# A change to a kernel

A Trainium2 kernel in raw Bass. Each change is traced through the code before it is run; then its result is given, and at the end why.

## The inputs

The reference program's inputs, by name, type and shape:

~~~text
L0_attn_x: float32 [8, 512, 256]
L0_attn_w_down_q: float32 [128, 256]
L0_attn_w_down_kv: float32 [128, 256]
L0_attn_w_up_q: float32 [1024, 128]
L0_attn_w_up_k: float32 [1024, 128]
L0_attn_w_up_v: float32 [1024, 128]
L0_attn_w_out: float32 [256, 1024]
L0_attn_ln_scale: float32 [256]
L0_attn_ln_bias: float32 [256]
L0_ffn_w1: float32 [1024, 256]
L0_ffn_b1: float32 [1024]
L0_ffn_w2: float32 [256, 1024]
L0_ffn_b2: float32 [256]
L1_attn_Wq: float32 [256, 256]
L1_attn_Wk: float32 [256, 256]
L1_attn_Wv: float32 [256, 256]
L1_attn_Wo: float32 [256, 256]
L1_ffn_Wg: float32 [256, 8]
L1_ffn_bg: float32 [8]
L1_ffn_W1: float32 [8, 256, 1024]
L1_ffn_b1: float32 [8, 1024]
L1_ffn_W2: float32 [8, 1024, 256]
L1_ffn_b2: float32 [8, 256]
~~~

## The kernel

This version passes the check below. Parts that the changes do not touch are left out, as marked.

~~~python
from contextlib import ExitStack
import numpy as np
import concourse.bass as bass
from concourse import mybir
F32 = mybir.dt.float32
F32R = mybir.dt.float32r
ALU = mybir.AluOpType
ACT = mybir.ActivationFunctionType
AX = mybir.AxisListType
P = 128
B, S, D = 8, 512, 256
T = B * S
NT = S // P
KC = D // P
# ... lines 15 to 34 left out
PE, DVE, ACTE, POOL = range(WORKERS)
class Stage:
# ... lines 37 to 41 left out
    def sb(self, name, shape, dt=F32):
        return self.ctx.enter_context(self.nc.sbuf_tensor(f"{self.name}_{name}", shape, dt))
    def bank(self, name, shape=(P, 512)):
        return self.ctx.enter_context(self.nc.psum_tensor(f"{self.name}_{name}", list(shape), F32))
    def lasting(self, name):
        return self.ctx.enter_context(self.nc.semaphore(f"{self.name}_{name}"))
# ... lines 48 to 92 left out
def stage_f(nc, x, w1_rows, w1_t, w2_t, b1, b2, wd_t, ln_sb, ident_d, part, latents, wq_t, wk_t, wv_t, rope_c, rope_s, first):
    with ExitStack() as ctx:
        st = Stage(nc, ctx, "f")
        sb, bank = st.sb, st.bank
# ... lines 97 to 137 left out
        with ExitStack() as early:
            def raw(name, shape):
                return early.enter_context(nc.sbuf_tensor(f"f_{name}", shape, F32))
# ... lines 141 to 570 left out
def stage_a(nc, spent, wo_t, neg_blocks_d, one_row_d, part, latents, inverses, x1, l1_wq, first, ahead):
    with ExitStack() as ctx:
# ... lines 573 to 684 left out
        with nc.Block() as block:
# ... lines 686 to 749 left out
            def _(pe):
# ... lines 751 to 777 left out
                def scores(u, t):
                    pair, done = begin("max", u, t)
                    pe.wait_ge(qk_hi_done, u + 1)
                    for h in range(2):
                        rows = slice(64 * h, 64 * h + 64)
                        last = nc.tensor.matmul(pair[:, h, :], qk_hi[rows, u % RQ, 0, t * P:(t + 1) * P],
                                                qk_hi[rows, u % RQ, 1, :], start=True, stop=True)
                    last.then_inc(done, 1)
# ... lines 786 to 792 left out
                def shifted(u, t):
# ... lines 794 to 804 left out
                    if t == 0:
                        if u + 1 < UNITS:
                            scores(u + 1, 0)
# ... lines 808 to 870 left out
                for t in range(NT):
                    scores(0, t)
                transpose_maxima(0)
                for u in range(UNITS):
# ... lines 875 to 877 left out
                    if u + 1 < UNITS:
                        scores(u + 1, 1)
# ... lines 880 to 886 left out
                    if u + 1 < UNITS:
                        scores(u + 1, 2)
# ... lines 889 to 893 left out
                    if u + 1 < UNITS:
                        scores(u + 1, 3)
# ... lines 896 to 1103 left out
NC1 = KC
VG = D + NE
CL = 32
def stage_b(nc, wq_t, wk_t, wvg_t, wo_t, bg, own2_d, causal_d, blocks_d, before_d, ident_d,
            lower_d, ids_d, starts_d, thresholds_d, weights, x1, out, dens, invs, rows, first, ahead, dispatch):
    with ExitStack() as ctx:
# ... lines 1110 to 1115 left out
        before = sb("before", [P, NE, NE])
# ... lines 1117 to 1130 left out
        ex = sb("ex", [P, NC1, S])
        qT = sb("qT", [P, 2, NC1, S])
        kT = sb("kT", [P, 2, NC1, S])
# ... lines 1134 to 1136 left out
        a = dispatch.scores
        state = sb("state", [P, NT - 1, NC1, 8, CL])
        part = sb("part", [P, NC1, 8, CL])
# ... lines 1140 to 1171 left out
        pS = st.bank("pS", (P, NC1, 8, CL))
# ... lines 1173 to 1189 left out
        masked = sem("masked")
# ... lines 1191 to 1220 left out
        def number_slot(b, t):
            for c in range(NC1):
                if t < 3:
                    number("xqk"[t], b, c)
            if t == 3:
                for i in range(NT):
                    number("v", b, i)
                for c in range(NC1):
# ... lines 1229 to 1266 left out
        with nc.Block() as block:
            @block.sync
            def _(sp):
# ... lines 1270 to 1287 left out
                        for i in range(2):
                            sp.dma_start(inv_rows[32 * j + 16 * i:32 * j + 16 * i + 16, :, :],
                                         invs[b % 2, j:j + 1, :].rearrange("j (c i q) -> j c i q", i=2, q=S)[:, :, i, :]
                                         .to_broadcast([16, 2, S])).then_inc(inv_in, 16)
                def first_rows():
                    sp.wait_ge(padded, 16 * (NE + 1))
                    sp.wait_ge(padded_late, 32)
                    for i in range(RM):
                        sp.wait_ge(sent[i], 32 * NT * ((B - 1 - i) // RM + 1))
                    wait_read(sp, "x", RM * ((B - 1) // RM), NC1 - 1)
                    sp.dma_start(ahead.xm[:, 0:TB, :], rows[0:TILE, :].rearrange("(t p) d -> p t d", p=P)).then_inc(rows_in, 16)
                def store(b):
                    wait_read(sp, "out", b, NT - 1)
                    sp.dma_start(tokens(out, b), x_t[b % RX][:, :, :]).then_inc(stored[b % RX], 16)
                for n in "kv":
                    sp.dma_start(raw[n][:], names[n][0]).then_inc(raw_in[n], 16)
                load(1)
                later = ((own2, own2_d), (causal, causal_d), (blocks, blocks_d), (before, before_d), (bg_row, bg), (wo, wo_t),
                         (lower, lower_d), (ids, ids_d), (starts, starts_d), (thresholds, thresholds_d))
                for dst, src in later:
                    sp.dma_start(dst[:], src).then_inc(loaded, 16)
                sp.dma_start(dispatch.raw[:], weights[0:P, :]).then_inc(dispatched, 16)
                for b in range(B):
                    if b + 2 < B:
                        load(b + 2)
                    if b >= 1:
                        invert(b - 1)
                        if b < LAST:
                            store(b - 1)
                sp.wait_ge(counted, 6)
                sp.dma_start(out[T:T + TILE, :].rearrange("(t p) d -> p t d", p=P), pad[:, :, 0:D]).then_inc(padded, 16)
                for e in range(3):
                    end_expert(sp, e)
                store(LAST - 1)
                first_rows()
                store(LAST)
                sp.wait_ge(dispatched, 16)
                sp.wait_ge(rows_in, 16)
                for i in range(RX):
                    sp.wait_ge(stored[i], 16 * B // RX)
            @block.tensor
            def _(pe):
                def begin(*what):
                    n = rounds[what]
                    if n >= 2:
                        pe.wait_ge(round_read[n % 2], n // 2)
                    return pG[n % 2], round_done[n % 2]
                def transpose_x(b, c):
                    bank, done = begin("x", b, c)
                    pe.wait_ge(ln_step, LN_ALL * (b + 1))
                    for t in range(NT):
                        last = nc.tensor.transpose(bank[:, t * P:(t + 1) * P], xm[b % RM][:, t, c * P:(c + 1) * P], ident[:])
                    last.then_inc(done, 1)
                def project(w, b, out_c):
                    bank, done = begin(w, b, out_c)
                    wait_read(pe, "x", b, NC1 - 1)
                    for c in range(KC):
                        cols = slice(c * D + out_c * P, c * D + (out_c + 1) * P)
                        last = product(nc, bank[:], w_hi[w][:, cols], w_lo[w][:, cols], xT_hi[:, c, :], xT_lo[:, c, :],
                                       c == 0, c == KC - 1)
                    last.then_inc(done, 1)
                def values(b, t):
                    bank, done = begin("v", b, t)
                    ts = slice(t * P, (t + 1) * P)
                    for c in range(KC):
                        cols = slice(c * VG, (c + 1) * VG)
                        last = product(nc, bank[:, 0:VG], xT_hi[:, c, ts], xT_lo[:, c, ts], w_hi["v"][:, cols],
                                       w_lo["v"][:, cols], c == 0, c == KC - 1)
                    last.then_inc(done, 1)
                def transpose_k(b, c):
                    bank, done = begin("k_nat", b, c)
                    wait_read(pe, "k", b, c)
                    for t in range(NT - 1):
                        last = nc.tensor.transpose(bank[:, t * P:(t + 1) * P], kT[:, b % 2, c, t * P:(t + 1) * P], ident[:])
                    last.then_inc(done, 1)
                def scores(b, t):
                    n = NT * b + t
                    ts = slice(t * P, (t + 1) * P)
                    for c in range(NC1):
                        if t == 0:
# ... lines 1368 to 1374 stand in the diff
                                                    kT[rows, b % 2, c, ts], q_own[rows, b % 2, c, :, ts],
                                                    start=True, stop=True)
                    last.then_inc(a_done, 1)
                def from_state(b, t):
                    n = NT * b + t
                    if t == 1:
                        pe.wait_ge(state_out, (NT - 1) * b + 1)
                    else:
                        pe.wait_ge(state_sum, (NT - 2) * b + t - 1)
                    pe.wait_ge(o_out, n)
                    for g in range(4):
                        for j in range(4):
                            nc.tensor.matmul(pO[32 * j:32 * j + 32, g, :], state[:, t - 1, g // 2, 2 * j + g % 2, :],
                                             qT[:, b % 2, g // 2, t * P:(t + 1) * P], start=(g == 0), stop=False)
                def update_state(b, t):
                    n = (NT - 1) * b + t
                    if t == 0:
                        for c in range(NC1):
                            wait_read(pe, "k_nat", b, c)
                        wait_read(pe, "v", b, NT - 1)
                    if n >= 1:
                        pe.wait_ge(state_out, n)
                    for c in range(NC1):
                        last = nc.tensor.matmul(pS[:, c, :, :], k_nat[:, b % 2, t, c * P:(c + 1) * P],
                                                v[:, b % 2, t, 8 * c:8 * c + 8, :], start=(c == 0),
                                                stop=(c == NC1 - 1))
                    last.then_inc(state_done, 1)
                def weigh(b, t):
                    n = NT * b + t
                    if t == 0:
                        wait_read(pe, "v", b, NT - 1)
                        if n >= 1:
                            pe.wait_ge(o_out, n)
                    for g in range(4):
                        if not g % 2:
                            pe.wait_ge(masked, NC1 * n + g // 2 + 1)
                        for j in range(4):
                            last = nc.tensor.matmul(pO[32 * j:32 * j + 32, g, :],
                                                    v[:, b % 2, t, 8 * (g // 2) + 2 * j + g % 2, :],
                                                    a[:, n % 2, j, g // 2, g % 2, :],
                                                    start=(t == 0 and g == 0), stop=(g == 3))
                    last.then_inc(o_done, 1)
                def project_out(b, t):
                    bank, done = begin("out", b, t)
                    if b == LAST:
                        wait_read(pe, "back", b, t)
                    else:
                        pe.wait_ge(norm_done, NT * b + t + 1)
                    for c in range(KC):
                        mine = o_back[:, t % 2, c, :] if b == LAST else o[:, b % 2, 2 * c, t * P:(t + 1) * P]
                        last = nc.tensor.matmul(bank[:, 0:D], mine, wo[:, c, :], start=(c == 0), stop=(c == KC - 1))
                    last.then_inc(done, 1)
                def turn(t):
                    bank, done = begin("turn", LAST, t)
                    pe.wait_ge(o_out, NT * LAST + t + 1)
                    for g in range(4):
                        last = nc.tensor.transpose(bank[:, g * P:(g + 1) * P], o[:, LAST % 2, g, t * P:(t + 1) * P], ident[:])
                    last.then_inc(done, 1)
                def turn_back(t):
                    bank, done = begin("back", LAST, t)
                    wait_read(pe, "turn", LAST, t)
                    for c in range(KC):
                        last = nc.tensor.transpose(bank[:, c * P:(c + 1) * P], o_own[:, t % 2, c * P:(c + 1) * P], ident[:])
                    last.then_inc(done, 1)
                def by_tokens(what, t):
                    if what == "turn":
                        turn(t)
                    elif what == "back":
                        turn_back(t)
                    elif what == "above":
                        project_out(LAST - 1, t)
                    else:
                        project_out(LAST, t)
                def rank(b):
                    bank, done = begin("rank", b)
                    pe.wait_ge(prior_step, (NT + 1) * (b + 1))
                    nc.tensor.matmul(bank[:, 0:NT * NE], lower[:], sel[:], start=True, stop=False)
                    nc.tensor.matmul(bank[:, 0:NT * NE], ones[:], prior[:, 0:NT, :], start=False, stop=True)
                    nc.tensor.matmul(bank[:, NT * NE:(NT + 1) * NE], ones[:], prior[:, NT, :], start=True,
                                     stop=True).then_inc(done, 1)
                def make(b, t):
                    for c in range(NC1):
                        if t == 0:
                            transpose_x(b, c)
                        elif t < 3:
                            project("xqk"[t], b, c)
                    if t == 3:
                        for i in range(NT):
                            values(b, i)
                        for c in range(NC1):
                            transpose_k(b, c)
                for t in range(NT):
                    if t >= 1:
# ... lines 1468 to 1480 stand in the diff
                            rank(b)
# ... lines 1482 to 1487 stand in the diff
                for what, i in end_rounds:
                    by_tokens(what, i)
            @block.vector
            def _(dve):
                def norm_variance(b):
                    dve.wait_ge(x_in[b % RX], 16 * (b // RX + (b % RX > 0)))
                    for t in range(NT):
                        nc.vector.bn_stats(stats[:, t, :], x_t[b % RX][:, t, :]).then_inc(ln_step, 1)
                    dve.wait_ge(ln_step, LN_ALL * b + NT)
                    for t in range(NT):
                        nc.vector.bn_aggr(mean_var[:, t, :], stats[:, t, :]).then_inc(ln_step, 1)
                    dve.wait_ge(ln_step, LN_ALL * b + 2 * NT)
                    nc.vector.tensor_scalar(small[:, 0, :], mean_var[:, :, 1], EPS, None, ALU.add).then_inc(ln_step, 1)
                def norm(b):
                    if b >= RM:
                        dve.wait_ge(sent[b % RM], 32 * NT * (b // RM))
                        wait_read(dve, "x", b - RM, NC1 - 1)
                    std, rstd, shift = (small[:, i, :] for i in (1, 2, 3))
                    dve.wait_ge(root, b + 1)
                    nc.vector.reciprocal(rstd, std).then_inc(ln_step, 1)
                    dve.wait_ge(ln_step, LN_ALL * b + 2 * NT + 2)
                    nc.vector.scalar_tensor_tensor(out=shift, in0=mean_var[:, :, 0], scalar=-1.0, in1=rstd,
                                                   op0=ALU.mult, op1=ALU.mult).then_inc(ln_step, 1)
                    dve.wait_ge(ln_step, LN_ALL * b + 2 * NT + 3)
                    for t in range(NT):
                        nc.vector.tensor_scalar(xm[b % RM][:, t, 0:D], x_t[b % RX][:, t, :], rstd[:, t:t + 1],
                                                shift[:, t:t + 1], ALU.mult, ALU.add).then_inc(ln_step, 1)
                def x_low(b, c):
                    bank, read = wait_filled(dve, "x", b, c)
                    dve.wait_ge(xT_hi_done, NC1 * b + c + 1)
                    nc.vector.tensor_tensor(xT_lo[:, c, :], bank[:], xT_hi[:, c, :], ALU.subtract).then_inc(read, 1)
                def feature(w, b, c):
                    bank, read = wait_filled(dve, w, b, c)
                    dve.wait_ge(ex_done, 2 * NC1 * b + NC1 * (w == "k") + c + 1)
                    if b >= 2:
                        dve.wait_ge(o_done, NT * (b - 1))
                    nc.vector.scalar_tensor_tensor(out=(qT if w == "q" else kT)[:, b % 2, c, :], in0=bank[:], scalar=0.0,
                                                   in1=ex[:, c, :], op0=ALU.max, op1=ALU.add).then_inc(read, 1)
                def mask(b, t):
                    n = NT * b + t
                    if n >= 2:
                        dve.wait_ge(o_done, n - 1)
                    dve.wait_ge(a_done, n + 1)
                    for c in range(NC1):
                        nc.vector.tensor_tensor(a[:, n % 2, :, c, :, :],
                                                pA[:, :, 2 * P * c:2 * P * (c + 1)].rearrange("p i (o q) -> p i o q", q=P),
                                                causal[:].unsqueeze(1).unsqueeze(1).to_broadcast([P, 4, 2, P]),
                                                ALU.mult).then_inc(masked, 1)
                def take_state(b, t):
                    n = (NT - 1) * b + t
                    dve.wait_ge(state_done, n + 1)
                    if t == 0 and b >= 1:
                        dve.wait_ge(o_done, NT * (b - 1) + 2)
                        dve.wait_ge(state_sum, (NT - 2) * (b - 1) + 1)
                    if t == 1 and b >= 1:
                        dve.wait_ge(state_sum, (NT - 2) * b)
                    if t == 2:
                        dve.wait_ge(state_sum, (NT - 2) * b + 1)
                    nc.vector.tensor_tensor(part[:] if t else state[:, 0, :, :, :], pS[:],
                                            blocks[:].unsqueeze(1).to_broadcast([P, NC1, 8, CL]),
                                            ALU.mult).then_inc(state_out, 1)
                def invert(b):
                    dve.wait_ge(den_in, 16 * (b + 1))
                    nc.vector.tensor_scalar(den[:], den[:], 1e-6, None, ALU.max).then_inc(inv_step, 1)
                    dve.wait_ge(inv_step, 2 * b + 1)
                    nc.vector.reciprocal(den[:], den[:]).then_inc(inv_step, 1)
                def normalise_own(t):
                    bank, read = wait_filled(dve, "turn", LAST, t)
                    if t >= 2:
                        wait_filled(dve, "back", LAST, t - 2)
                    inv = inv_own[:, t % 2, :]
                    nc.vector.tensor_scalar(inv, bank[:, DE:S:CL], 1e-6, None, ALU.max).then_inc(own_step, 1)
                    dve.wait_ge(own_step, 2 * t + 1)
                    nc.vector.reciprocal(inv, inv).then_inc(own_step, 1)
                    dve.wait_ge(own_step, 2 * t + 2)
                    for c in range(KC):
                        last = nc.vector.tensor_tensor(
                            o_own[:, t % 2, c * P:(c + 1) * P].rearrange("p (j i d) -> p i j d", i=2, d=DE),
                            bank[:, 2 * c * P:2 * (c + 1) * P].rearrange("p (i j e) -> p i j e", i=2, e=CL)[:, :, :, 0:DE],
                            inv[:, 8 * c:8 * c + 8].rearrange("p (i j) -> p i j", i=2).unsqueeze(3).to_broadcast([P, 2, 4, DE]),
# ... lines 1568 to 1627 left out
                def make(b, t):
                    for c in range(NC1):
# ... lines 1630 to 1692 left out
            def _(act):
# ... lines 1694 to 1701 left out
                def exponential(w, b, c):
                    bank, _ = wait_filled(act, w, b, c)
                    n = 2 * NC1 * b + NC1 * (w == "k") + c
# ... lines 1705 to 1738 left out
                def make(b, t):
                    for c in range(NC1):
# ... lines 1741 to 1744 left out
                    if t == 3:
                        for i in range(NT):
                            values(b, i)
                        for c in range(NC1):
# ... lines 1749 to 1792 left out
            def _(pool):
# ... lines 1794 to 1799 left out
                def own_queries(b):
                    for c in range(NC1):
# ... lines 1802 to 2197 left out
class First:
    def __init__(self, nc, ctx):
        def sb(name, shape, dt=F32):
            return ctx.enter_context(nc.sbuf_tensor(f"first_{name}", shape, dt))
# ... lines 2202 to 2205 left out
class Ahead:
    def __init__(self, nc, ctx, first):
        def sb(name, shape):
            return ctx.enter_context(nc.sbuf_tensor(f"ahead_{name}", shape, F32))
# ... lines 2210 to 2212 left out
class Dispatch:
    def __init__(self, nc, ctx):
        def sb(name, shape, dt=F32):
            return ctx.enter_context(nc.sbuf_tensor(f"d_{name}", shape, dt))
# ... lines 2217 to 2220 left out
        with ExitStack() as early:
            self.scores = early.enter_context(nc.sbuf_tensor("d_scores", [P, 2, 4, NC1, 2, P], F32))
            self.own = early.enter_context(nc.sbuf_tensor("d_own", [P, 2, NC1, 2, S], F32))
# ... lines 2224 to 2251 left out
~~~

## The check

Each version is built for the chip and then run in the instruction-level simulator with its race detector on. The run must end, and the outputs must be finite and agree with the reference within bounds. A version can fail by a data race, a semaphore race, a deadlock, NaN or inf, wrong values, a read of memory that it has not written, or a refusal by the build. The simulator fills memory that was never written with NaN and refuses most reads of bytes that still belong to an earlier tile.

## Change 1, to the kernel above

~~~diff
--- before.py
+++ after.py
@@ -1368,7 +1368,7 @@
                             wait_read(pe, "k", b, c)
                             pe.wait_ge(q_own_done, 2 * (NC1 * b + c + 1))
                         if n >= 1:
-                            pe.wait_ge(masked, NC1 * n)
+                            pe.wait_ge(masked, NC1 * (n - 1) + c + 1)
                         for i in range(4):
                             rows = slice(32 * i, 32 * i + 32)
                             last = nc.tensor.matmul(pA[:, i, 2 * P * c:2 * P * (c + 1)].rearrange("p (o q) -> p o q", o=2),
@@ -1468,13 +1468,13 @@
                         pe.wait_ge(w_lo_done, t)
                     make(0, t)
                 pe.wait_ge(loaded, 16 * LATER)
+                scores(0, 0)
                 for b in range(B):
                     for t in range(NT):
-                        scores(b, t)
+                        if t < NT - 1:
+                            update_state(b, t)
                         if t >= 1:
                             from_state(b, t)
-                        if t < NT - 1:
-                            update_state(b, t)
                         if b + 1 < B:
                             make(b + 1, t)
                         if t == rank_at(b):
@@ -1482,6 +1482,8 @@
                         if b == LAST and t == 3:
                             turn(0)
                             turn(1)
+                        if NT * b + t + 1 < NT * B:
+                            scores(b + (t + 1) // NT, (t + 1) % NT)
                         weigh(b, t)
                         for i in outs_at(b, t):
                             project_out(b - 1, i)
~~~

### Trace

1. The diff, hunk by hunk.
 - `scores`: the wait on `masked` goes from `NC1 * n` to `NC1 * (n - 1) + c + 1`. It guards PE writes into `pA`.
 - Main loop: `scores(0, 0)` is hoisted before the `b` loop, `scores(b, t)` leaves the head of the trip, and `update_state` (`pS`, `state_done`) moves ahead of `from_state` (`pO`).
 - Later in the trip, `scores` of index n+1 is inserted before `weigh(b, t)`, guarded by `NT * b + t + 1 < NT * B`.

2. Trip count. T=4096, S=512 and P=128 give NT=4, with B=8 and NC1=2. The hoisted call is n=0. Trip (0,0) issues n=1, trip (0,3) issues `scores(1, 0)`, and trip (7,2) issues n=31. In trip (7,3), 32 < 32 is false. Each of 32 score rounds is issued once and in order, so `a_done` still reaches n+1 after round n.

3. Does `scores(b+1, 0)` come too early for its inputs? It waits on `wait_read(pe, "k", b, c)` and `q_own_done >= 2 * (NC1 * b + c + 1)` with the new b. `make(b + 1, 0..3)` precedes it on PE, so the k projection of t=2 is already issued. `feature` for batch b+1 waits at most `o_done >= NT * b`, which `weigh(b-1, 3)` supplies earlier. The printed side is satisfied. Pool's waits in `own_queries` are left out.

4. Can mask and weigh form a cycle? For n=5, PE needs `masked` from mask(4); mask(4) needs `o_done >= 3` and `a_done >= 5`. weigh(2) and scores(4) both precede on PE. mask(5) then needs `o_done >= 4`, that is weigh(3), also earlier. No cycle appears in these lines, and `a[:, n % 2]` is overwritten only after its reader two rounds back.

5. Does the swap of `update_state` and `from_state` break the state chain? At (b,1), `update_state` waits `state_out >= 3b+1`, from `take_state(b, 0)`, whose matmul was issued in trip 0. `from_state(b, 1)` waits the same value. At t=2, `update_state` waits `state_out >= 3b+2`, while `take_state(b, 2)` waits `state_sum >= 2b+1`, a Pool sum of the earlier part. `pS` and `pO` are different tensors, so the group in `pO` from `from_state` through `weigh` is not disturbed by the swap. This closes on the printed waits.

6. What geometry has `pA`? `pA[:, i, 2 * P * c:2 * P * (c + 1)]` takes i=0..3 and columns 0:256 for c=0, 256:512 for c=1. A row of 512 fp32 is 2048 bytes, one bank. The other tensors fit that reading: `pS` holds 2·8·32=512 fp32, `pO` indexes 4·128=512, and `pG` has two banks, so four banks for `pA` make eight. Thus both values of c for one i sit in the same bank, and M=128 covers all four quadrants.

7. Which accesses does the new wait let overlap? Take n=1. PE issues c=0 after `masked >= 2 * 0 + 0 + 1 = 1`. DVE's mask(0) issues c=0 then c=1; only the first has incremented. Its c=1 instruction reads `pA[:, :, 256:512]`, all four banks, while PE writes `pA[:, i, 0:256]` in those banks. The former threshold was 2, which covered both reads. At a middle round, n=17, the new c=0 threshold is 33 and the former 34; at n=31 they are 61 and 62.

8. Does another wait order them? `weigh(n)` waits `masked >= NC1 * n + 2` at g=2, but now stands after `scores(n+1)`. `weigh(n-1)` covers only mask(n-1). `round_read`, `state_out` and `o_out` waits in between concern other DVE or ACT work; mask c=1 signals only `masked`, and a later DVE increment would imply its end only through hidden queue order. On trip (7,t) no `make` intervenes. The bytes are disjoint, but the Trainium skill's PSUM page says a TensorE write and a VectorE read in one bank and quadrant collide even at disjoint columns, and asks for guards by bank.

9. Does `start=True` on c=0 harm c=1? Both groups are single matmuls with start and stop, and clearing bits leaves data, so values survive apart from the collision.

10. Weighing: loop order, counts and state waits hold on the printed lines. The weakened `masked` wait leaves a PE write and a DVE read unordered in one PSUM bank. The hidden Pool and DVE order could only add a hang. The forecast is a bank conflict reported as a race, less certain where unrelated work separates the two in time.

Verdict before the run: it fails with a data race (chance of passing: 23 in 100).

### Result

The version failed with a data race.

~~~text
PsumBankConflict: PSUM bank conflict (core 0): PE WRITE(b_pA) and the earlier DVE READ(b_pA) both use PSUM bank 2, partitions 0-31, and nothing orders them: the earlier instruction is DVE instruction #889 and engine PE is only synchronized with DVE instructions through #888.
Prior Instruction I-15312 : DVE TensorTensor out=[dt.float32@d_scores_set+256:[[4096, 128], [512, 4], [1, 256]]] in=[dt.float32@b_pA_set+256:[[2048, 128], [512, 4], [1, 256]], dt.float32@b_causal_set:[[128, 128], [0, 4], [0, 2], [1, 128]]] op=AluOpType.mult  update:S[b_masked]++1
Current Instruction I-13034 :  PE Matmult wait:S[b_masked]>=1 out=[dt.float32@b_pA_set:[[2048, 128], [1, 256]]] in=[dt.float32@d_own_set+128:[[4096, 32], [512, 2], [1, 128]], dt.float32@b_kT_set+128:[[2048, 32], [1, 128]]] start_tensor_calc=True stop_tensor_calc=True tile_size=(32, 128) tile_position=(0, 0) 
~~~

## Trying a fix

Steps 6 to 8 found it. PE's `S[b_masked]>=1` is n=1, c=0 in `scores`; DVE #889 is mask(0), c=1, reading `b_pA_set+256`, and PE knows only #888. Both touch bank 2. The wait must count both reads, `NC1 * n`.

~~~diff
--- before.py
+++ after.py
@@ -1369,5 +1369,5 @@
                             pe.wait_ge(q_own_done, 2 * (NC1 * b + c + 1))
                         if n >= 1:
-                            pe.wait_ge(masked, NC1 * (n - 1) + c + 1)
+                            pe.wait_ge(masked, NC1 * n)
                         for i in range(4):
                             rows = slice(32 * i, 32 * i + 32)
~~~

Before either half of round n is written, `masked` at 2n means both reads of mask(n-1) have ended, so no access to the four banks of `pA` overlaps. mask(n-1) needs `a_done` n and, from n=3, `o_done` n-2, both supplied by work that PE issues earlier, so the printed lines form no cycle. The early scores and the earlier `update_state` remain. The main risk is a hidden Pool, ACT or DVE order that hangs or races with them. Chance of passing: 86 in 100.

The patched version passed the check.

The run confirms that the patch cures the fault: with `NC1 * n` back, the check passes with the new loop order, the early scores and the earlier `update_state` in place (the patched version was not run on a chip). It gives up the overlap of the c=0 score writes with the c=1 mask read; for c=1 both formulas give the same threshold. The hidden order that the forecast feared brought no failure.

## Why change 1 failed

The rule is on the Trainium skill's PSUM page: TensorE and VectorE may not access one bank and quadrant at the same time, even at disjoint columns. Before the change the old wait protected these lines, since both halves of a score round waited for both mask reads of the round before.

A chip can be harmed: the page reports `PSUM_COLLISION`, status 1004 and wrong read data when such accesses coincide. Whether they coincide in this kernel was not tried.

The trace in hindsight. The forecast was right. Steps 6 to 8 decided it. The thresholds recount as stated: 33 and 34 at n=17, 61 and 62 at n=31. One sentence of step 10 goes too far: the hidden DVE order could not only add a hang, since by step 8 a later DVE increment that PE awaits might also have ordered the pair. The result settles the doubt in step 8: no other wait orders the pair at n=1. The patched version keeps the new loop order, so its pass settles, for the check, the doubts of steps 3 to 5 about left-out Pool and DVE lines and the hang that step 10 left open. Step 10's remark that unrelated work might separate the accesses in time had no bearing on a check of ordering.

To carry over. When a semaphore wait over a PSUM tensor is split per column half, work out whether the halves share a 2 KiB bank; if they do, every access by one engine must be ordered with every access by another engine to the same bank and 32-partition quadrant, reads and writes alike, not only with those of the same columns.
